# Masked 3×3 depthwise convolution with weights generated from pooled input

A Trainium2 kernel in raw Bass, and a series of changes to it. Each change is traced through the code, then its result is given.

Each batch of `x` is 48 tiles of 128 partitions by 2048 floats, four channels to a tile. ScalarE sums each tile into a column of `sums`; TensorE, VectorE and ScalarE then run the small network that turns those sums into four taps per channel. The convolution of a tile is shared: TensorE handles part of rows 0 to 4 in `conv_ps`, ScalarE moves that into `out_ring` and starts rows 5 to 7, and VectorE adds the remaining taps. While one batch is convolved, ScalarE loads and pools the next through `pool_ring` and the 16 `resident` slots. Counting semaphores such as `reloaded`, `loaded`, `summed` and `conv_done` order the queues.

## The reference

~~~python
import numpy as np
import jax
import jax.numpy as jnp
def _softmax(x, axis=-1):
    return jax.nn.softmax(x, axis=axis)
def _gelu(x):
    return jax.nn.gelu(x, approximate=True)
def _silu(x):
    return jax.nn.silu(x)
def _sigmoid(x):
    return jax.nn.sigmoid(x)
def _layernorm(x, axis=-1, eps=1e-5):
    m = jnp.mean(x, axis=axis, keepdims=True)
    v = jnp.var(x, axis=axis, keepdims=True)
    return (x - m) / jnp.sqrt(v + eps)
def _scatter_add(tgt, idx, src, axis=0):
    return tgt.at[idx].add(src)
def _segment_sum(src, seg, n):
    return jax.ops.segment_sum(src, seg, n)
kernel_name = 'mk_conv_seq_d1_conv_nchw192_552333'
def setup_inputs(seed: int = 0):
    np.random.seed(seed)
    _w = jnp.asarray
    def _rec_inputs():
        import jax
        import jax.numpy as jnp
        _gk = jax.random.key(seed)
        x = -4.65e-05 + 0.9999 * jax.random.normal(jax.random.fold_in(_gk, 1), (4, 192, 256, 256), jnp.float32)
        return x
    x = _rec_inputs()
    def _L0_conv_setup():
        import jax, jax.numpy as jnp
        import numpy as np
        DIM = 192
        K = 3
        RED = 4
        B, H, W = (4, 256, 256)
        EPS = 1e-05
        def _make_mask():
            m = np.ones((DIM, 1, K, K), np.float32)
            m[:, :, K // 2, K // 2:] = 0.0
            m[:, :, K // 2 + 1:] = 0.0
            return jnp.asarray(m)
        MASK = _make_mask()
        key = jax.random.key(seed)
        ks = jax.random.split(key, 4)
        r = DIM // RED
        return {'x': jax.random.normal(ks[0], (B, DIM, H, W), jnp.float32), 'w1': jax.random.normal(ks[1], (r, DIM), jnp.float32) * 0.05, 'gamma': jnp.ones((r,), jnp.float32), 'beta': jnp.zeros((r,), jnp.float32), 'running_mean': jnp.zeros((r,), jnp.float32), 'running_var': jnp.ones((r,), jnp.float32), 'w2': jax.random.normal(ks[2], (DIM * K * K, r), jnp.float32) * 0.05, 'b2': jnp.zeros((DIM * K * K,), jnp.float32), 'bias': jnp.zeros((DIM,), jnp.float32)}
    _L0_conv_all = _L0_conv_setup()
    _L0_conv_in = {k: v for k, v in _L0_conv_all.items() if k in ('w1', 'gamma', 'beta', 'running_mean', 'running_var', 'w2', 'b2', 'bias', )}
    del _L0_conv_all
    return {
        "x": x,
        "L0_conv_w1": _L0_conv_in["w1"],
        "L0_conv_gamma": _L0_conv_in["gamma"],
        "L0_conv_beta": _L0_conv_in["beta"],
        "L0_conv_running_mean": _L0_conv_in["running_mean"],
        "L0_conv_running_var": _L0_conv_in["running_var"],
        "L0_conv_w2": _L0_conv_in["w2"],
        "L0_conv_b2": _L0_conv_in["b2"],
        "L0_conv_bias": _L0_conv_in["bias"],
    }
def reference(x, L0_conv_w1, L0_conv_gamma, L0_conv_beta, L0_conv_running_mean, L0_conv_running_var, L0_conv_w2, L0_conv_b2, L0_conv_bias):
    import jax
    import jax.numpy as jnp
    def _L0_conv_ref(x, w1, gamma, beta, running_mean, running_var, w2, b2, bias):
        import jax, jax.numpy as jnp
        import numpy as np
        DIM = 192
        K = 3
        RED = 4
        B, H, W = (4, 256, 256)
        EPS = 1e-05
        def _make_mask():
            m = np.ones((DIM, 1, K, K), np.float32)
            m[:, :, K // 2, K // 2:] = 0.0
            m[:, :, K // 2 + 1:] = 0.0
            return jnp.asarray(m)
        MASK = _make_mask()
        b, c, h, w = x.shape
        pooled = x.mean(axis=(2, 3))
        t = pooled @ w1.T
        t = gamma * (t - running_mean) * jax.lax.rsqrt(running_var + EPS) + beta
        t = jax.nn.relu(t)
        wt = t @ w2.T + b2
        wt = wt.reshape(b * DIM, 1, K, K) * jnp.tile(MASK, (b, 1, 1, 1))
        out = jax.lax.conv_general_dilated(x.reshape(1, b * c, h, w), wt, window_strides=(1, 1), padding=((1, 1), (1, 1)), feature_group_count=b * DIM, dimension_numbers=('NCHW', 'OIHW', 'NCHW'))
        out = out + jnp.tile(bias, (b,))[None, :, None, None]
        return out.reshape(b, c, h, w)
    def _gn(v, G=32, eps=1e-5):
        B_, C_, H_, W_ = v.shape
        g = v.reshape(B_, G, C_ // G, H_, W_)
        m = jnp.mean(g, axis=(2, 3, 4), keepdims=True)
        s = jnp.var(g, axis=(2, 3, 4), keepdims=True)
        return ((g - m) / jnp.sqrt(s + eps)).reshape(v.shape)
    def _ln_c(v, eps=1e-6):
        m = jnp.mean(v, axis=1, keepdims=True)
        s = jnp.var(v, axis=1, keepdims=True)
        return (v - m) / jnp.sqrt(s + eps)
    def _ln_t(v, eps=1e-5):
        m = jnp.mean(v, axis=-1, keepdims=True)
        s = jnp.var(v, axis=-1, keepdims=True)
        return (v - m) / jnp.sqrt(s + eps)
    def _to_tokens(v):
        B_, C_, H_, W_ = v.shape
        return v.reshape(B_, C_, H_ * W_).transpose(0, 2, 1)
    def _from_tokens(t, like):
        B_, C_, H_, W_ = like.shape
        return t.transpose(0, 2, 1).reshape(B_, C_, H_, W_)
    x = _L0_conv_ref(x, L0_conv_w1, L0_conv_gamma, L0_conv_beta, L0_conv_running_mean, L0_conv_running_var, L0_conv_w2, L0_conv_b2, L0_conv_bias)
    return x
_drawn_inputs = setup_inputs
def setup_inputs(seed=0):
    import zlib
    import numpy as np
    out = dict(_drawn_inputs(seed))
    spreads = {'L0_conv_gamma': (1.0, 0.2),
     'L0_conv_beta': (0.0, 0.1),
     'L0_conv_running_mean': (0.0, 0.1),
     'L0_conv_running_var': (1.0, 0.6),
     'L0_conv_b2': (0.0, 0.1),
     'L0_conv_bias': (0.0, 0.1)}
    factors = {'L0_conv_w1': 8.0}
    for name, (base, spread) in spreads.items():
        noise = np.random.default_rng([zlib.crc32(name.encode()), seed]).standard_normal(out[name].shape)
        drawn = base * np.exp(spread * noise) if base else spread * noise
        out[name] = jnp.asarray(drawn.astype(out[name].dtype))
    for name, factor in factors.items():
        out[name] = (out[name] * factor).astype(out[name].dtype)
    return out
~~~

## The kernel

This version passes the check below.

~~~python
from contextlib import ExitStack
import numpy as np
import concourse.bass as bass
from concourse import mybir
F32 = mybir.dt.float32
U8 = mybir.dt.uint8
ALU = mybir.AluOpType
ACT = mybir.ActivationFunctionType
B, C, H, W = 4, 192, 256, 256
HID = C // 4
TAPS = 4
EPS = 1e-5
P = 128
ROWS = 8
BLK = H // ROWS
CPT = P // BLK
TPB = C // CPT
FREE = ROWS * W
STEPS = 4
GROUPS = TPB // STEPS
RES = 16
RP = 2
RC = 4
RO = 2
STREAM = TPB - RES
PE_ROWS = 5
NMAT = 5
G_RES = RES // STEPS
CHAIN_GROUPS = 2
ITEMS = [6] * G_RES + [4] * (GROUPS - G_RES - CHAIN_GROUPS) + [0] * CHAIN_GROUPS
assert sum(ITEMS) == TPB
FIRST = [sum(ITEMS[:g]) for g in range(GROUPS + 1)]
def spread(items):
    return [list(range(items * s // STEPS, items * (s + 1) // STEPS)) for s in range(STEPS)]
def runs():
    def kind(g):
        lo, hi = FIRST[g] + RP - 1, FIRST[g + 1] + RP - 1
        if ITEMS[g] == 0 or hi > TPB or lo < STREAM < hi:
            return ("alone", g)
        return (ITEMS[g], lo >= STREAM, g >= G_RES)
    out, g = [], 0
    while g < GROUPS:
        e = g + 1
        while e < GROUPS and kind(e) == kind(g):
            e += 1
        out.append((g, e))
        g = e
    return out
def conv_kernel(nc, x, w1, gamma, beta, mean, var, w2, b2, bias, out):
    x_t = x.rearrange("b c (k r) w -> (b c k r w)", r=ROWS).rearrange("(g p f) -> g p f", p=P, f=FREE)
    out_t = out.rearrange("b c (k r) w -> (b c k r w)", r=ROWS).rearrange("(g p f) -> g p f", p=P, f=FREE)
    with ExitStack() as ctx:
        def sb(name, shape, dt=F32):
            return ctx.enter_context(nc.sbuf_tensor(name, shape, dt))
        def sem(name):
            return ctx.enter_context(nc.semaphore(name))
        resident = sb("resident", [P, RES * FREE])
        pool_ring = sb("pool_ring", [P, RP * FREE])
        conv_ring = sb("conv_ring", [P, RC * FREE])
        out_ring = sb("out_ring", [P, RO * FREE])
        unused = sb("unused", [P, FREE], U8)
        sums = sb("sums", [P, TPB])
        w1_sb = sb("w1_sb", [TPB, CPT, HID])
        w2_sb = sb("w2_sb", [HID + 1, CPT, TPB * TAPS])
        masks = sb("masks", [P, 2, P])
        mats = sb("mats", [P, 2, NMAT, P])
        taps = sb("taps", [P, B * TPB * TAPS])
        bias_sb = sb("bias_sb", [P, TPB + 2])
        bias_now = sb("bias_now", [P, 2])
        chan = sb("chan", [P, CPT])
        pooled = sb("pooled", [TPB, CPT])
        bn = sb("bn", [HID, 8])
        h_sb = sb("h_sb", [HID + 1, BLK])
        GAMMA, BETA, MEAN, VAR, ROOT, RSTD, TMP, Z = (bn[:, i:i + 1] for i in range(8))
        conv_ps = [ctx.enter_context(nc.psum_tensor(f"conv_ps{i}", [P, 3 * 512], F32)) for i in range(2)]
        net_ps = ctx.enter_context(nc.psum_tensor("net_ps", [P, 512], F32))
        taps_ps = ctx.enter_context(nc.psum_tensor("taps_ps", [P, 512], F32))
        loaded = [sem(f"loaded{i}") for i in range(RP)]
        reloaded = [sem(f"reloaded{i}") for i in range(RC)]
        stored = [sem(f"stored{i}") for i in range(RO)]
        const_in = sem("const_in")
        masks_set = sem("masks_set")
        chan_set = sem("chan_set")
        bn_set = sem("bn_set")
        summed = sem("summed")
        mats_built = sem("mats_built")
        ps_full = sem("ps_full")
        started = sem("started")
        moved = sem("moved")
        tap0_in = sem("tap0_in")
        tap2_in = sem("tap2_in")
        conv_done = sem("conv_done")
        pooled_ps = sem("pooled_ps")
        pooled_sb = sem("pooled_sb")
        hid_ps = sem("hid_ps")
        z_set = sem("z_set")
        h_set = sem("h_set")
        taps_full = sem("taps_full")
        taps_set = sem("taps_set")
        def rows(t, lo, hi, c0=0, c1=W):
            return t.rearrange("p (r w) -> p r w", w=W)[:, lo:hi, c0:c1]
        def slot(ring, i):
            return ring[:, bass.ds(i * FREE, FREE)]
        def x_tile(g, s, gb):
            if gb:
                return slot(resident, g * STEPS + s)
            return slot(conv_ring, s % RC)
        def tap(n, k):
            return taps[:, bass.ds(n * TAPS + k, 1)]
        def schedule(eng, group, opening=None):
            def batch(b, kind):
                if opening and kind != "last":
                    opening(b)
                for lo, hi in runs():
                    if kind == "first" and lo == 0:
                        group(b, 0, lo, kind)
                        lo = 1
                    if hi - lo > 1:
                        with eng.Fori(lo, hi) as g:
                            group(b, g, lo, kind)
                    elif hi - lo == 1:
                        group(b, lo, lo, kind)
            batch(0, "first")
            with eng.Fori(1, B - 1) as b:
                batch(b, "middle")
            batch(B - 1, "last")
        block = ctx.enter_context(nc.Block())
        @block.sync
        def _(sp):
            def load0(g, s, tile, dst):
                sp.dma_start(dst, x_t[tile]).then_inc(reloaded[s], 16)
            for s in range(RC):
                load0(0, s, RES + s, slot(conv_ring, s))
            sp.dma_start(w1_sb[:, :, :], w1).then_inc(const_in, 16)
            sp.dma_start(w2_sb[0:HID, :, :], w2).then_inc(const_in, 16)
            sp.dma_start(w2_sb[HID:HID + 1, :, :], b2).then_inc(const_in, 16)
            for i, v in enumerate((gamma, beta, mean, var)):
                sp.dma_start(bn[:, i:i + 1], v.rearrange("(r a) -> r a", a=1)).then_inc(const_in, 16)
            for q in range(CPT):
                sp.dma_start(bias_sb[q * BLK:(q + 1) * BLK, :],
                             bias[q:q + 1, :].to_broadcast([BLK, TPB + 2])).then_inc(const_in, 16)
            with sp.Fori(1, STREAM // RC) as g:
                for s in range(RC):
                    sp.wait_ge(summed, (g - 1) * RC + s + 1)
                    load0(g, s, g * RC + s + RES, slot(conv_ring, s))
            with sp.Fori(0, RES // RC) as g:
                for s in range(RC):
                    sp.wait_ge(summed, g * RC + (STREAM - RC + s + 1))
                    load0(g, s, g * RC + s, slot(resident, g * RC + s))
            def store(n, s):
                sp.dma_start(out_t[n], slot(out_ring, s % RO)).then_inc(stored[s % RO], 16)
            def group(b, g, g0, kind):
                for s in range(STEPS):
                    n = b * TPB + g * STEPS + s
                    if not (kind == "first" and g0 == 0 and isinstance(g, int) and g == 0):
                        sp.wait_ge(conv_done, n - RC + 1)
                        store(n - RC, s)
                    if g0 >= G_RES:
                        if kind == "first" and g0 == G_RES:
                            sp.wait_ge(summed, STREAM)
                        sp.dma_start(slot(conv_ring, s), x_t[n]).then_inc(reloaded[s], 16)
            schedule(sp, group)
            for s in range(RC):
                n = B * TPB - RC + s
                sp.wait_ge(conv_done, n + 1)
                store(n, s)
            for s in range(RO):
                sp.wait_ge(stored[s], 16 * (B * TPB // RO))
        def reloads(b, g, s):
            return 16 * (TPB // RC + b * (STREAM // RC) + (g - G_RES) + 1)
        @block.gpsimd
        def _(gp):
            gp.memset(masks[:, :, :], 0.0).then_inc(masks_set, 1)
            gp.memset(h_sb[:, :], 1.0).then_inc(masks_set, 1)
            gp.wait_ge(masks_set, 2)
            for i in range(2):
                gp.affine_select(out=masks[:, i, :], in_=masks[:, i, :], compare_op=ALU.not_equal, fill=1.0,
                                 base=i, pattern=[[-1, P]], channel_multiplier=1).then_inc(masks_set, 1)
            gp.wait_ge(masks_set, 4)
            gp.memset(masks[:, 1, 0:P:BLK], 0.0).then_inc(masks_set, 1)
        MASKS_SET = 5
        CONSTS = 16 * (7 + CPT)
        def ready(eng):
            eng.wait_ge(masks_set, MASKS_SET)
        @block.scalar
        def _(act):
            act.wait_ge(bn_set, 1)
            act.activation(ROOT, TMP, ACT.Sqrt).then_inc(bn_set, 1)
            def pool(t, src, before):
                act.wait_ge(summed, before)
                act.activation(unused[:, :], src, ACT.Copy, accum_out=sums[:, bass.ds(t, 1)]).then_inc(summed, 1)
            def pool_first(g, s, stream):
                ready(act)
                act.wait_ge(reloaded[s], (g + 1) * 16)
                if stream:
                    pool(g * RC + s + RES, slot(conv_ring, s), g * RC + s)
                else:
                    pool(g * RC + s - STREAM, slot(resident, g * RC + s - STREAM), g * RC + s)
            for s in range(RC):
                pool_first(0, s, True)
            with act.Fori(1, STREAM // RC) as g:
                for s in range(RC):
                    pool_first(g, s, True)
            with act.Fori(STREAM // RC, TPB // RC) as g:
                for s in range(RC):
                    pool_first(g, s, False)
            def net_pooled(b):
                ready(act)
                act.wait_ge(pooled_ps, b + 1)
                act.activation(pooled[:, :], net_ps[0:TPB, 0:CPT], ACT.Copy, scale=1.0 / (H * W))\
                   .then_inc(pooled_sb, 1)
            def net_hidden(b):
                ready(act)
                act.wait_ge(z_set, b + 1)
                act.activation(h_sb[0:HID, :], Z.to_broadcast([HID, BLK]), ACT.Relu, bias=BETA)\
                   .then_inc(h_set, 1)
            def p1_load(b, item, par, is_stream, free_wait):
                if free_wait is not None:
                    act.wait_ge(summed, free_wait)
                if is_stream:
                    act.dma_start(slot(pool_ring, par), x_t[b * TPB + item + RES]).then_inc(loaded[par], 16)
                else:
                    act.wait_ge(conv_done, (b - 1) * TPB + (item - STREAM) + 1)
                    act.dma_start(slot(resident, item - STREAM), x_t[b * TPB + (item - STREAM)])\
                       .then_inc(loaded[par], 16)
            net_pooled(0)
            net_hidden(0)
            def opening(b):
                for j in range(RP - 1):
                    p1_load(b + 1, j, j % RP, True, (b + 1) * TPB)
            def pool_load(b, g0, first_item, j):
                ahead = FIRST[g0] + j + RP - 1
                item = first_item + j + RP - 1
                if ahead < TPB:
                    p1_load(b + 1, item, (j + RP - 1) % RP, ahead < STREAM, (b + 1) * TPB + item - RP + 1)
            def pool_item(b, g0, first_item, j):
                item = first_item + j
                ready(act)
                act.wait_ge(loaded[j % RP], (b * TPB + first_item) * (16 // RP) + 16 * (j // RP + 1))
                if j == 0 and g0 == 0:
                    act.wait_ge(pooled_ps, b + 1)
                if FIRST[g0] + j < STREAM:
                    pool(item + RES, slot(pool_ring, j % RP), (b + 1) * TPB + item)
                else:
                    pool(item - STREAM, slot(resident, item - STREAM), (b + 1) * TPB + item)
            def group(b, g, g0, kind):
                last = kind == "last"
                items = spread(0 if last else ITEMS[g0])
                first_item = FIRST[g0] + (g - g0) * ITEMS[g0]
                chain = [s + STEPS * (g0 - (GROUPS - CHAIN_GROUPS)) for s in range(STEPS)]
                for s in range(STEPS):
                    n = b * TPB + g * STEPS + s
                    if len(items[s]) == 2:
                        pool_load(b, g0, first_item, items[s][0])
                        pool_item(b, g0, first_item, items[s][0])
                        pool_load(b, g0, first_item, items[s][1])
                    elif items[s]:
                        pool_load(b, g0, first_item, items[s][0])
                    if chain[s] == 2 and not last:
                        net_pooled(b + 1)
                    if chain[s] == 4 and not last:
                        net_hidden(b + 1)
                    o = slot(out_ring, s % RO)
                    xt = x_tile(g, s, g0 < G_RES)
                    ready(act)
                    if s == 0 and g0 == 0:
                        act.wait_ge(taps_set, b + 1)
                    if not (kind == "first" and g0 == 0 and isinstance(g, int) and g == 0 and s < RO):
                        act.wait_ge(stored[s % RO], (b * TPB + g * STEPS) * (16 // RO) + 16 * (s // RO))
                    if g0 >= G_RES:
                        act.wait_ge(reloaded[s], reloads(b, g, s))
                    act.activation(rows(o, PE_ROWS, ROWS), rows(xt, PE_ROWS - 1, ROWS - 1), ACT.Identity,
                                   scale=tap(n, 1), bias=bias_sb[:, bass.ds(g * STEPS + s, 1)])\
                       .then_inc(started, 1)
                    act.wait_ge(ps_full, n + 1)
                    act.activation(o[:, 0:PE_ROWS * W], conv_ps[s % 2][:, W:W + PE_ROWS * W], ACT.Identity,
                                   bias=bias_now[:, s % 2:s % 2 + 1]).then_inc(moved, 1)
                    if items[s]:
                        pool_item(b, g0, first_item, items[s][-1])
            schedule(act, group, opening)
        @block.tensor
        def _(pe):
            def mm(out_ap, lhsT, rhs, start, stop):
                return nc.tensor.matmul(out_ap, lhsT, rhs, start=start, stop=stop)
            def net_mean(b):
                ready(pe)
                pe.wait_ge(summed, (b + 1) * TPB)
                mm(net_ps[0:TPB, 0:CPT], sums[:, :], chan[:, :], True, True).then_inc(pooled_ps, 1)
            def net_w1(b):
                ready(pe)
                pe.wait_ge(pooled_sb, b + 1)
                for q in range(CPT):
                    last = mm(net_ps[0:HID, 8:9], w1_sb[:, q, :], pooled[:, q:q + 1], q == 0, q == CPT - 1)
                last.then_inc(hid_ps, 1)
            def net_w2(b):
                ready(pe)
                pe.wait_ge(h_set, b + 1)
                for q in range(CPT):
                    last = mm(taps_ps[q * BLK:(q + 1) * BLK, 0:TPB * TAPS], h_sb[:, :], w2_sb[:, q, :], True, True)
                last.then_inc(taps_full, 1)
            pe.wait_ge(const_in, CONSTS)
            pe.wait_ge(masks_set, MASKS_SET)
            pe.wait_ge(chan_set, 1 + CPT)
            net_mean(0)
            net_w1(0)
            net_w2(0)
            def group(b, g, g0, kind):
                for s in range(STEPS):
                    n = b * TPB + g * STEPS + s
                    chain = s + STEPS * (g0 - (GROUPS - CHAIN_GROUPS))
                    if kind != "last":
                        if chain == 1:
                            net_mean(b + 1)
                        if chain == 3:
                            net_w1(b + 1)
                        if chain == 5:
                            net_w2(b + 1)
                    ps = conv_ps[s % 2]
                    xt = x_tile(g, s, g0 < G_RES)
                    d0, d1, s0, s1, s2 = (mats[:, s % 2, i, :] for i in range(NMAT))
                    pe.wait_ge(mats_built, n + 1)
                    if g0 >= G_RES:
                        pe.wait_ge(reloaded[s], reloads(b, g, s))
                    if not (kind == "first" and g0 == 0 and isinstance(g, int) and g == 0 and s < 2):
                        pe.wait_ge(moved, n - 1)
                    mm(ps[:, W:2 * W], s1, xt[:, 7 * W:8 * W], True, False)
                    mm(ps[:, W + 1:2 * W], s0, xt[:, 7 * W:8 * W - 1], False, False)
                    mm(ps[:, W:2 * W - 1], s2, xt[:, 7 * W + 1:8 * W], False, True)
                    for r in range(1, PE_ROWS, 2):
                        o = ps[:, W + r * W:W + (r + 2) * W]
                        mm(o, d1, xt[:, (r - 1) * W:(r + 1) * W], True, False)
                        last = mm(rows(o, 0, 2, 1, W), d0, rows(xt, r - 1, r + 1, 0, W - 1), False, True)
                    last.then_inc(ps_full, 1)
            schedule(pe, group)
        @block.vector
        def _(dve):
            V = nc.vector
            V.memset(chan[:, :], 0.0).then_inc(chan_set, 1)
            dve.wait_ge(chan_set, 1)
            for q in range(CPT):
                V.memset(chan[q * BLK:(q + 1) * BLK, q:q + 1], 1.0).then_inc(chan_set, 1)
            dve.wait_ge(const_in, CONSTS)
            V.tensor_scalar(TMP, VAR, EPS, None, ALU.add).then_inc(bn_set, 1)
            dve.wait_ge(bn_set, 2)
            V.reciprocal(RSTD, ROOT).then_inc(bn_set, 1)
            dve.wait_ge(bn_set, 3)
            V.tensor_tensor(ROOT, RSTD, RSTD, ALU.mult).then_inc(bn_set, 1)
            dve.wait_ge(bn_set, 4)
            V.tensor_tensor(ROOT, ROOT, TMP, ALU.mult).then_inc(bn_set, 1)
            dve.wait_ge(bn_set, 5)
            V.tensor_scalar(ROOT, ROOT, -0.5, 1.5, ALU.mult, ALU.add).then_inc(bn_set, 1)
            dve.wait_ge(bn_set, 6)
            V.tensor_tensor(RSTD, RSTD, ROOT, ALU.mult).then_inc(bn_set, 1)
            dve.wait_ge(bn_set, 7)
            V.tensor_tensor(GAMMA, GAMMA, RSTD, ALU.mult).then_inc(bn_set, 1)
            def net_norm(b):
                dve.wait_ge(hid_ps, b + 1)
                V.tensor_scalar(Z, net_ps[0:HID, 8:9], MEAN, GAMMA, ALU.subtract, ALU.mult).then_inc(z_set, 1)
            def net_taps(b):
                dve.wait_ge(taps_full, b + 1)
                V.tensor_copy(taps[:, bass.ds(b * (TPB * TAPS), TPB * TAPS)], taps_ps[:, 0:TPB * TAPS])\
                 .then_inc(taps_set, 1)
            def build(n, t, par):
                V.tensor_copy(bias_now[:, par:par + 1], bias_sb[:, bass.ds(t, 1)])
                for i, (m, k) in enumerate(((0, 0), (0, 1), (1, 0), (1, 1), (1, 2))):
                    last = V.tensor_scalar(mats[:, par, i, :], masks[:, m, :], tap(n, k), None, ALU.mult)
                last.then_inc(mats_built, 1)
            dve.wait_ge(masks_set, MASKS_SET)
            dve.wait_ge(bn_set, 8)
            net_norm(0)
            net_taps(0)
            dve.wait_ge(taps_set, 1)
            build(0, 0, 0)
            build(1, 1, 1)
            def add_tap(o, xr, n, k):
                return V.scalar_tensor_tensor(o, xr, tap(n, k), o, ALU.mult, ALU.add)
            def group(b, g, g0, kind):
                for s in range(STEPS):
                    n = b * TPB + g * STEPS + s
                    chain = s + STEPS * (g0 - (GROUPS - CHAIN_GROUPS))
                    if kind != "last":
                        if chain == 4:
                            net_norm(b + 1)
                        if chain == 6:
                            net_taps(b + 1)
                            dve.wait_ge(taps_set, b + 2)
                    o = slot(out_ring, s % RO)
                    xt = x_tile(g, s, g0 < G_RES)
                    dve.wait_ge(started, n + 1)
                    add_tap(rows(o, PE_ROWS, ROWS, 1, W), rows(xt, PE_ROWS - 1, ROWS - 1, 0, W - 1), n, 0)\
                        .then_inc(tap0_in, 1)
                    dve.wait_ge(moved, n + 1)
                    dve.wait_ge(tap0_in, n + 1)
                    add_tap(rows(o, 1, ROWS, 0, W - 1), rows(xt, 0, ROWS - 1, 1, W), n, 2).then_inc(tap2_in, 1)
                    if not (kind == "last" and chain >= 6):
                        build(n + 2, g * STEPS + s + 2, s % 2)
                    dve.wait_ge(tap2_in, n + 1)
                    add_tap(rows(o, 0, ROWS, 1, W), rows(xt, 0, ROWS, 0, W - 1), n, 3).then_inc(conv_done, 1)
            schedule(dve, group)
_OUT = (B, C, H, W)
def kernel(**inputs):
    import concourse.bacc as bacc
    from concourse.bass_utils import run_bass_kernel_spmd
    a = {k.replace("L0_conv_", ""): np.asarray(v) for k, v in inputs.items()}
    w1 = np.ascontiguousarray(a["w1"].T.reshape(TPB, CPT, HID))
    w2 = a["w2"].reshape(TPB, CPT, 9, HID)[:, :, :TAPS, :]
    w2 = np.ascontiguousarray(w2.transpose(3, 1, 0, 2).reshape(HID, CPT, TPB * TAPS))
    b2 = a["b2"].reshape(TPB, CPT, 9)[:, :, :TAPS]
    b2 = np.ascontiguousarray(b2.transpose(1, 0, 2).reshape(1, CPT, TPB * TAPS))
    bias = a["bias"].reshape(TPB, CPT).T
    bias = np.ascontiguousarray(np.concatenate([bias, bias[:, :2]], axis=1))
    arrays = {"x": np.ascontiguousarray(a["x"]), "w1": w1, "gamma": a["gamma"], "beta": a["beta"],
              "mean": a["running_mean"], "var": a["running_var"], "w2": w2, "b2": b2, "bias": bias}
    nc = bacc.Bacc("TRN2", target_bir_lowering=False, num_devices=1)
    aps = [nc.dram_tensor(f"{k}_dram", v.shape, mybir.dt.from_np(v.dtype), kind="ExternalInput").ap()
           for k, v in arrays.items()]
    out = nc.dram_tensor("out_dram", _OUT, F32, kind="ExternalOutput").ap()
    conv_kernel(nc, *aps, out)
    r = run_bass_kernel_spmd(nc, [{f"{k}_dram": v for k, v in arrays.items()}], core_ids=[0])
    return r.results[0]["out_dram"]
~~~

## The check

Each version is built for the chip and then run in the instruction-level simulator with its race detector on. The run must end, and the outputs must be finite and agree with the reference within bounds. A version can fail by a data race (a PSUM bank conflict among them), a semaphore race, a deadlock, NaN or inf, wrong values, a read of memory that it has not written, or a refusal by the build. The simulator fills memory that was never written with NaN and refuses most reads of bytes that still belong to an earlier tile.

## Change 1, to the kernel above

~~~diff
--- before.py
+++ after.py
@@ -64,6 +64,7 @@
         w2_sb = sb("w2_sb", [HID + 1, CPT, TPB * TAPS])
         masks = sb("masks", [P, 2, P])
         mats = sb("mats", [P, 2, NMAT, P])
+        halves = sb("halves", [P, TPB])
         taps = sb("taps", [P, B * TPB * TAPS])
         bias_sb = sb("bias_sb", [P, TPB + 2])
         bias_now = sb("bias_now", [P, 2])
@@ -75,6 +76,7 @@
         conv_ps = [ctx.enter_context(nc.psum_tensor(f"conv_ps{i}", [P, 3 * 512], F32)) for i in range(2)]
         net_ps = ctx.enter_context(nc.psum_tensor("net_ps", [P, 512], F32))
         taps_ps = ctx.enter_context(nc.psum_tensor("taps_ps", [P, 512], F32))
+        sums_ps = net_ps[:, 64:64 + 2 * TPB]
         loaded = [sem(f"loaded{i}") for i in range(RP)]
         reloaded = [sem(f"reloaded{i}") for i in range(RC)]
         stored = [sem(f"stored{i}") for i in range(RO)]
@@ -90,6 +92,7 @@
         tap0_in = sem("tap0_in")
         tap2_in = sem("tap2_in")
         conv_done = sem("conv_done")
+        halves_in = sem("halves_in")
         pooled_ps = sem("pooled_ps")
         pooled_sb = sem("pooled_sb")
         hid_ps = sem("hid_ps")
@@ -189,21 +192,16 @@
             def pool(t, src, before):
                 act.wait_ge(summed, before)
                 act.activation(unused[:, :], src, ACT.Copy, accum_out=sums[:, bass.ds(t, 1)]).then_inc(summed, 1)
-            def pool_first(g, s, stream):
-                ready(act)
-                act.wait_ge(reloaded[s], (g + 1) * 16)
-                if stream:
+            with act.Fori(0, STREAM // RC) as g:
+                for s in range(RC):
+                    ready(act)
+                    act.wait_ge(reloaded[s], (g + 1) * 16)
                     pool(g * RC + s + RES, slot(conv_ring, s), g * RC + s)
-                else:
-                    pool(g * RC + s - STREAM, slot(resident, g * RC + s - STREAM), g * RC + s)
-            for s in range(RC):
-                pool_first(0, s, True)
-            with act.Fori(1, STREAM // RC) as g:
+            with act.Fori(0, RES // RC) as g:
                 for s in range(RC):
-                    pool_first(g, s, True)
-            with act.Fori(STREAM // RC, TPB // RC) as g:
-                for s in range(RC):
-                    pool_first(g, s, False)
+                    ready(act)
+                    act.wait_ge(reloaded[s], (g + 1 + STREAM // RC) * 16)
+                    pool(g * RC + s, slot(resident, g * RC + s), g * RC + s + STREAM)
             def net_pooled(b):
                 ready(act)
                 act.wait_ge(pooled_ps, b + 1)
~~~

This change adds a `halves` buffer, a `sums_ps` view of `net_ps` and a `halves_in` semaphore, and rewrites the first-batch pooling as two loops, over `conv_ring` and then `resident`. Two things are to be checked: whether every `reloaded` and `summed` wait in the new loops names the count reached by the tile being pooled, and whether `halves` fits in SBUF beside the existing buffers.

The sync queue issues every load that these loops await. Four calls fill `conv_ring`, then `sp.Fori(1, STREAM // RC)` adds seven more per slot. The load of trip g brings `reloaded[s]` to (g + 1) * 16, which is what the first loop awaits. After eight loads the count is 128, and the four `resident` loads raise it to 144, 160, 176 and 192. The second loop awaits `(g + 1 + STREAM // RC) * 16`, the same four values, and reads the slot that this load filled.

The `before` arguments run 0 to 31, then 32 to 47. Each equals the number of earlier pools, so writes to `unused` follow one another. Each further load waits for the pool of the previous load on its semaphore, so one load per `reloaded[s]` is in flight.

Per partition, `resident` and the three rings take 196608 bytes and the other buffers 15696. Adding 192 for `halves` gives 212496, below the about 208 KiB that the Trainium skill's page "SBUF — State Buffer" gives as usable.

Verdict: it passes the check.

Result: the version passed the check.

## Change 2, on top of change 1

This one passes the check and is taken as given; a later change starts from it.

~~~diff
--- before.py
+++ after.py
@@ -64,7 +64,6 @@
         w2_sb = sb("w2_sb", [HID + 1, CPT, TPB * TAPS])
         masks = sb("masks", [P, 2, P])
         mats = sb("mats", [P, 2, NMAT, P])
-        halves = sb("halves", [P, TPB])
         taps = sb("taps", [P, B * TPB * TAPS])
         bias_sb = sb("bias_sb", [P, TPB + 2])
         bias_now = sb("bias_now", [P, 2])
@@ -76,7 +75,6 @@
         conv_ps = [ctx.enter_context(nc.psum_tensor(f"conv_ps{i}", [P, 3 * 512], F32)) for i in range(2)]
         net_ps = ctx.enter_context(nc.psum_tensor("net_ps", [P, 512], F32))
         taps_ps = ctx.enter_context(nc.psum_tensor("taps_ps", [P, 512], F32))
-        sums_ps = net_ps[:, 64:64 + 2 * TPB]
         loaded = [sem(f"loaded{i}") for i in range(RP)]
         reloaded = [sem(f"reloaded{i}") for i in range(RC)]
         stored = [sem(f"stored{i}") for i in range(RO)]
@@ -92,7 +90,6 @@
         tap0_in = sem("tap0_in")
         tap2_in = sem("tap2_in")
         conv_done = sem("conv_done")
-        halves_in = sem("halves_in")
         pooled_ps = sem("pooled_ps")
         pooled_sb = sem("pooled_sb")
         hid_ps = sem("hid_ps")
~~~

## Change 3, on top of change 1

~~~diff
--- before.py
+++ after.py
@@ -3,7 +3,7 @@
 import concourse.bass as bass
 from concourse import mybir
 F32 = mybir.dt.float32
-U8 = mybir.dt.uint8
+BF16 = mybir.dt.bfloat16
 ALU = mybir.AluOpType
 ACT = mybir.ActivationFunctionType
 B, C, H, W = 4, 192, 256, 256
@@ -58,8 +58,7 @@
         pool_ring = sb("pool_ring", [P, RP * FREE])
         conv_ring = sb("conv_ring", [P, RC * FREE])
         out_ring = sb("out_ring", [P, RO * FREE])
-        unused = sb("unused", [P, FREE], U8)
-        sums = sb("sums", [P, TPB])
+        junk = sb("junk", [P, FREE // 2], BF16)
         w1_sb = sb("w1_sb", [TPB, CPT, HID])
         w2_sb = sb("w2_sb", [HID + 1, CPT, TPB * TAPS])
         masks = sb("masks", [P, 2, P])
@@ -189,19 +188,22 @@
         def _(act):
             act.wait_ge(bn_set, 1)
             act.activation(ROOT, TMP, ACT.Sqrt).then_inc(bn_set, 1)
-            def pool(t, src, before):
-                act.wait_ge(summed, before)
-                act.activation(unused[:, :], src, ACT.Copy, accum_out=sums[:, bass.ds(t, 1)]).then_inc(summed, 1)
+            def pool(t, src):
+                half = FREE // 2
+                for i in range(2):
+                    a = act.activation(junk[:, :], src[:, i * half:(i + 1) * half], ACT.Copy,
+                                       accum_out=sums_ps[:, bass.ds(t * 2 + i, 1)])
+                a.then_inc(summed, 1)
             with act.Fori(0, STREAM // RC) as g:
                 for s in range(RC):
                     ready(act)
                     act.wait_ge(reloaded[s], (g + 1) * 16)
-                    pool(g * RC + s + RES, slot(conv_ring, s), g * RC + s)
+                    pool(g * RC + s + RES, slot(conv_ring, s))
             with act.Fori(0, RES // RC) as g:
                 for s in range(RC):
                     ready(act)
                     act.wait_ge(reloaded[s], (g + 1 + STREAM // RC) * 16)
-                    pool(g * RC + s, slot(resident, g * RC + s), g * RC + s + STREAM)
+                    pool(g * RC + s, slot(resident, g * RC + s))
             def net_pooled(b):
                 ready(act)
                 act.wait_ge(pooled_ps, b + 1)
@@ -226,21 +228,6 @@
             def opening(b):
                 for j in range(RP - 1):
                     p1_load(b + 1, j, j % RP, True, (b + 1) * TPB)
-            def pool_load(b, g0, first_item, j):
-                ahead = FIRST[g0] + j + RP - 1
-                item = first_item + j + RP - 1
-                if ahead < TPB:
-                    p1_load(b + 1, item, (j + RP - 1) % RP, ahead < STREAM, (b + 1) * TPB + item - RP + 1)
-            def pool_item(b, g0, first_item, j):
-                item = first_item + j
-                ready(act)
-                act.wait_ge(loaded[j % RP], (b * TPB + first_item) * (16 // RP) + 16 * (j // RP + 1))
-                if j == 0 and g0 == 0:
-                    act.wait_ge(pooled_ps, b + 1)
-                if FIRST[g0] + j < STREAM:
-                    pool(item + RES, slot(pool_ring, j % RP), (b + 1) * TPB + item)
-                else:
-                    pool(item - STREAM, slot(resident, item - STREAM), (b + 1) * TPB + item)
             def group(b, g, g0, kind):
                 last = kind == "last"
                 items = spread(0 if last else ITEMS[g0])
@@ -248,12 +235,12 @@
                 chain = [s + STEPS * (g0 - (GROUPS - CHAIN_GROUPS)) for s in range(STEPS)]
                 for s in range(STEPS):
                     n = b * TPB + g * STEPS + s
-                    if len(items[s]) == 2:
-                        pool_load(b, g0, first_item, items[s][0])
-                        pool_item(b, g0, first_item, items[s][0])
-                        pool_load(b, g0, first_item, items[s][1])
-                    elif items[s]:
-                        pool_load(b, g0, first_item, items[s][0])
+                    for j in items[s]:
+                        ahead = FIRST[g0] + j + RP - 1
+                        item = first_item + j + RP - 1
+                        par = (j + RP - 1) % RP
+                        if ahead < TPB:
+                            p1_load(b + 1, item, par, ahead < STREAM, (b + 1) * TPB + item - RP + 1)
                     if chain[s] == 2 and not last:
                         net_pooled(b + 1)
                     if chain[s] == 4 and not last:
@@ -273,8 +260,17 @@
                     act.wait_ge(ps_full, n + 1)
                     act.activation(o[:, 0:PE_ROWS * W], conv_ps[s % 2][:, W:W + PE_ROWS * W], ACT.Identity,
                                    bias=bias_now[:, s % 2:s % 2 + 1]).then_inc(moved, 1)
-                    if items[s]:
-                        pool_item(b, g0, first_item, items[s][-1])
+                    for j in items[s]:
+                        here = FIRST[g0] + j
+                        item = first_item + j
+                        ready(act)
+                        act.wait_ge(loaded[j % RP], (b * TPB + first_item) * (16 // RP) + 16 * (j // RP + 1))
+                        if j == 0 and g0 == 0:
+                            act.wait_ge(halves_in, b + 1)
+                        if here < STREAM:
+                            pool(item + RES, slot(pool_ring, j % RP))
+                        else:
+                            pool(item - STREAM, slot(resident, item - STREAM))
             schedule(act, group, opening)
         @block.tensor
         def _(pe):
@@ -282,8 +278,8 @@
                 return nc.tensor.matmul(out_ap, lhsT, rhs, start=start, stop=stop)
             def net_mean(b):
                 ready(pe)
-                pe.wait_ge(summed, (b + 1) * TPB)
-                mm(net_ps[0:TPB, 0:CPT], sums[:, :], chan[:, :], True, True).then_inc(pooled_ps, 1)
+                pe.wait_ge(halves_in, b + 1)
+                mm(net_ps[0:TPB, 0:CPT], halves[:, :], chan[:, :], True, True).then_inc(pooled_ps, 1)
             def net_w1(b):
                 ready(pe)
                 pe.wait_ge(pooled_sb, b + 1)
~~~

This change makes `pool` write two half-tile sums into `sums_ps`, has `net_mean` read `halves` after waiting on `halves_in`, and inlines `pool_load` and `pool_item` as separate loops around the convolution step. Two things are to be checked: whether each `summed` count awaited in `p1_load` is reached by earlier scalar-engine work, and whether some engine fills `halves` and raises `halves_in` for every batch.

In group 0's step with items [1, 2], the new first loop calls `p1_load` for both. The second call loads item 3 and waits for `summed` at (b + 1) * 48 + 2, while only item 0 has been pooled, giving + 1. Item 1 is pooled later on the same queue, so that wait could never pass.

`net_mean` waits for `halves_in` at b + 1, yet no instruction writes `halves` and none raises `halves_in`. TensorE would park at `net_mean(0)`, and ScalarE at `net_pooled(0)`, before any `p1_load`.

Earlier still, ScalarE makes its first `pool` call, on `conv_ring` slot 0. Both passes of `for i in range(2)` write all of `junk[:, :]`. Only the second carries `then_inc(summed, 1)`, no wait stands between them, and the wait on `before` is gone. The Trainium skill's page "ScalarE: Activation LUTs" says back-to-back ACTIVATEs overlap, so queue order does not show that the first write ended. The second half's write to `junk` races the first's. Nothing reads `junk`, so this overlap alone would not harm a chip; the missing `halves_in` would hang it.

Verdict: it fails with a data race.

Result: the version failed with a data race.

~~~text
RaceCondition: Single-core race (core 0)
WRITE(junk) without proper synchronization with prior op WRITE(junk) which is Activation instruction #2, but this WRITE is only synchronized with Activation instructions through #0.
Prior Instruction I-936 : ACT Activation out=[dt.bfloat16@junk_set:[[1024, 128], [1, 1024]], dt.float32@net_ps_set:R[Activation_tmp_934][[512, 128], [1, 1]]] in=[dt.float32@conv_ring_set:[[8192, 128], [1, 1024]], 0, 1, 0] func=ActivationFunctionType.Copy 
Current Instruction I-943 : ACT Activation out=[dt.bfloat16@junk_set:[[1024, 128], [1, 1024]], dt.float32@net_ps_set:R[Activation_tmp_941][[512, 128], [1, 1]]] in=[dt.float32@conv_ring_set+1024:[[8192, 128], [1, 1024]], 0, 1, 0] func=ActivationFunctionType.Copy  update:S[summed]++1
~~~

## Change 4, on top of change 2

~~~diff
--- before.py
+++ after.py
@@ -270,8 +270,17 @@
                     act.wait_ge(ps_full, n + 1)
                     act.activation(o[:, 0:PE_ROWS * W], conv_ps[s % 2][:, W:W + PE_ROWS * W], ACT.Identity,
                                    bias=bias_now[:, s % 2:s % 2 + 1]).then_inc(moved, 1)
-                    if items[s]:
-                        pool_item(b, g0, first_item, items[s][-1])
+                    for j in items[s]:
+                        here = FIRST[g0] + j
+                        item = first_item + j
+                        ready(act)
+                        act.wait_ge(loaded[j % RP], (b * TPB + first_item) * (16 // RP) + 16 * (j // RP + 1))
+                        if j == 0 and g0 == 0:
+                            act.wait_ge(pooled_ps, b + 1)
+                        if here < STREAM:
+                            pool(item + RES, slot(pool_ring, j % RP), (b + 1) * TPB + item)
+                        else:
+                            pool(item - STREAM, slot(resident, item - STREAM), (b + 1) * TPB + item)
             schedule(act, group, opening)
         @block.tensor
         def _(pe):
~~~

This change puts an inline loop over all of `items[s]`, with its own `loaded` wait and `pool` call, where `pool_item` was called after the `moved` activation. Two things are to be checked: whether the `pool_ring` or `resident` data behind each `pool` call is the item named by `j`, and whether `summed` rises once per item given the pooling done earlier in the step.

`pool_ring` has RP = 2 slots, and a streamed item j of a group sits in slot j % 2. In group 0 the list for s = 1 is [1, 2]. The unchanged code at the head of the step issues `pool_load` for j = 1 (item 2, slot 0), then `pool_item` for j = 1 (item 1, slot 1), then `pool_load` for j = 2 (item 3, slot 1). That last load waits until `summed` counts the pool of item 1, after which slot 1 belongs to item 3.

The new loop after `moved` begins again with j = 1. Its `loaded` wait in batch 0 is 0 * 8 + 16 * (0 + 1) = 16, the count that item 1 left; item 3's completion makes 32. Nothing between the load and this `pool` waits for 32, so the activation may read slot 1 during item 3's DMA. On a chip, column 17 of `sums` could then be computed from another tile's bytes.

`summed` is wrong as well: items 1 and 4 of each six-item group count twice, 56 for each batch pooled this way where `net_mean` expects 48. The racing read is itself the first surplus pool, so the race comes first.

Verdict: it fails with a data race.

Result: the version failed with a data race.

~~~text
RaceCondition: Single-core race (core 0)
READ(pool_ring) without proper synchronization with prior op WRITE(pool_ring) that updates loaded1 to 32, but this READ only waited on loaded1 >= 16. The prior op is SDMA packets on HWDGE queue of Activation (qActDynamicHW) engines 0,1,2,3,4,5,6,7,8,9,10,11,12,13,14,15 (#3 on engine 0).
Prior Instruction I-1082 : ACT DMACopy wait:S[summed]>=50 out=[dt.float32@pool_ring_set+2048:[[4096, 128], [1, 2048]]] in=[dt.float32@x_dram_set+17563648:[[2048, 128], [1, 2048]]] queue=qActDynamicHW mode=Copy oob_is_err=True cce_op=AluOpType.bypass single_packet=False ant_dge_precooked=True  update:S[loaded1]+=16
[cut]
~~~
